# A change to a kernel

A Trainium2 kernel in raw Bass. Each change is traced through the code before it is run; then its result is given, and at the end why.

## The inputs

From the reference program:

~~~python
kernel_name = 'mk_vit_tower_cls_d1_tok_img256_r4_dd69ae'
~~~

The reference program's inputs, by name, type and shape:

~~~text
x: float32 [16, 3, 64, 64]
cls_tok: float32 [1, 1, 64]
L0_tok_ln1_g: float32 [192]
L0_tok_ln1_b: float32 [192]
L0_tok_W1: float32 [192, 64]
L0_tok_b1: float32 [64]
L0_tok_ln2_g: float32 [64]
L0_tok_ln2_b: float32 [64]
L0_tok_Wp1: float32 [64, 64]
L0_tok_bp1: float32 [64]
L0_tok_lnp_g: float32 [64]
L0_tok_lnp_b: float32 [64]
L0_tok_Wp2: float32 [64, 64]
L0_tok_bp2: float32 [64]
L0_attn_Wq: float32 [64, 64]
L0_attn_Wk: float32 [64, 64]
L0_attn_Wv: float32 [64, 64]
L0_attn_bias_table: float32 [1023, 8]
L0_attn_ln_gamma: float32 [64]
L0_attn_ln_beta: float32 [64]
L0_ffn_attention_mask: float32 [8, 1, 1, 1024]
L0_ffn_wr: float32 [64, 1]
L0_ffn_br: float32 [1]
L0_ffn_w1: float32 [64, 256]
L0_ffn_b1: float32 [256]
L0_ffn_w2: float32 [256, 64]
L0_ffn_b2: float32 [64]
~~~

## The kernel

This version passes the check below. Parts that the changes do not touch are left out, as marked.

~~~python
from contextlib import ExitStack
import numpy as np
import concourse.bass as bass
from concourse import mybir
F32 = mybir.dt.float32
BF16 = mybir.dt.bfloat16
I32 = mybir.dt.int32
ALU = mybir.AluOpType
ACT = mybir.ActivationFunctionType
AX = mybir.AxisListType.X
B, J, E, H, D = 16, 64, 64, 8, 8
NP = B // 2
S = 3 * J + 1
PF = 192
PK = PF // 2
NT = 8
HID = 256
U = S + 2 * J
KEEP = int(0.5 * S) - 1
ROUNDS = (KEEP + 7) // 8
SPARE = 8 * ROUNDS - KEEP
TAKEN = -3.0e38
G = 4
GC = 2 * S
BT = (5, 3, 6, 2)
CB = (5, 3, 6, 2)
RB = (4, 7, 1, 0)
UB = ((5, 7), (3, 1), (6, 0))
WB = 4
FB = (2, 4)
MB, XB = (0, 6, 2, 0), {2: 5, 3: 6}
PAIRS = 2 * G
SLOTS = 4
KB, QB, VB = (4, 4), (2, 5), (1, 0)
NC = NP // 2
HG = H // 2
SB, TB = ((2, 3), (6, 7)), 4
PVB = (1, 0, 1, 0)
TABLE = [(0, 0), (1, 0), (0, 1), (1, 1)]
TURN_BANK = {(0, 0): 6, (0, 1): 7, (1, 0): 5, (1, 1): 3}
LN_EXP = "natural_log_exp_and_others"
EPS = 1e-5
CONST = [("cent", 128), ("same_head", 128), ("headmask", HG), ("half", 2)]
TOKW = [("wp1", 64), ("wp2", 64), ("b1", 1), ("bp1", 1), ("bp2", 1), ("cls", 1), ("g2", 1), ("b2", 1),
        ("g3", 1), ("b3", 1), ("a_gamma", 1), ("a_beta", 1), ("ffn_b2", 1)]
ATTW = [("wp2_bd", 128), ("wq_bd", 128), ("wk_bd", 128), ("wv_bd", 128), ("wv", 64), ("wv_pair", 128)]
FFNW = [("ffn_w1", 256), ("ffn_w2", 128), ("ffn_b1", 2), ("wr_rows", NP * 32)]
def columns(fields):
    at, out = 0, {}
    for name, n in fields:
        out[name] = (at, at + n)
        at += n
    return out, at
def row_of(p):
    return 32 * (p % 4) + 2 * (p // 4)
def bc(ap, axis, n):
    shape = list(ap.shape)
    return ap.unsqueeze(axis).broadcast_to(shape[:axis] + [n] + shape[axis:])
def build(nc, patches_tm, w1_pack, identity, const, tokw, attw, ffnw, toeplitz, table_cls,
          vx_start, br, out):
    with ExitStack() as ctx:
        def sb(name, *shape, dtype=F32):
            return ctx.enter_context(nc.sbuf_tensor(name, list(shape), dtype))
        def sem(name):
            return ctx.enter_context(nc.semaphore(name))
        banks = ctx.enter_context(nc.psum_tensor("bank", [128, 8, 512], F32))
        bank = [banks[:, i, :] for i in range(8)]
        ptm = sb("ptm", 128, NT, PF)
        pfm = sb("pfm", PK, 2, 2, 2, 256)
        w1p = sb("w1p", PK, 2 * E + 4)
        idn = sb("idn", 128, 128)
        cst = sb("cst", 128, columns(CONST)[1])
        tkw = sb("tkw", 128, columns(TOKW)[1])
        atw = sb("atw", 128, columns(ATTW)[1])
        ffw = sb("ffw", 128, columns(FFNW)[1])
        toep = sb("toep", 128, 4, U)
        tcls = sb("tcls", 128, 2, H)
        br_col = sb("br_col", 128, 1)
        def view(tile, fields, name):
            a, b = columns(fields)[0][name]
            return tile[:, a:b]
        ident, cent, half = idn[:, :], view(cst, CONST, "cent"), view(cst, CONST, "half")
        w1 = w1p[:, 0:2 * E].rearrange("p (c f) -> p c f", c=2)
        warm = sb("warm", 128, 512, dtype=BF16)
        eps = sb("eps", 128, 1)
        inv_pf = sb("inv_pf", PK, PK)
        one = sb("one", 128, 1)
        same = sb("same", 128, 128)
        same_image = same[:, :]
        gw = sb("gw", PK, 2, E)
# ... lines 91 to 158 left out
        cfac0 = sb("cfac0", 128, 2, H)
        cfac = sb("cfac", 128, 2, H)
        cterm = sb("cterm", 128, 2, H, D)
        tb = sb("tb", 128, 2, B, E)
        zz = sb("zz", 128, G, 2, S)
        zq = sb("zq", 128, G, GC)
        rstd = sb("rstd", 128, G, GC)
        zr = sb("zr", 128, G, 2, S)
        h2 = sb("h2", 128, G, 2, S)
        x2 = sb("x2", 128, G, GC)
        xh = sb("xh", 128, G, GC)
        gl = sb("gl", 128, 2 * SLOTS, GC)
        wts = sb("wts", 128, S + SPARE)
        cur = sb("cur", 128, 2, S + SPARE)
        top8 = sb("top8", 128, ROUNDS, 8)
        mw = sb("mw", 128, S)
        yb = zz[:, :, :, :].rearrange("p g a q -> p g (a q)")
        yw = zr[:, :, :, :].rearrange("p g a q -> p g (a q)")
        res = zq
        names = """
            in_w1 in_tokw in_tm0 in_tm1 turned_psum pfm_ready in_ident in_const in_attw in_toep in_ffnw in_br
            set_pool in_vx gw_ready colmean_ready gwc_ready gwf_ready wg_ready wg_bd_ready wp2s_ready
            wp2c_ready raw0_psum raw0_ready c0_psum c0_ready c23_psum c23_ready raw1_psum raw1_ready
            c1_psum c1_ready neg_ready cap_ready csq_ready csv_psum rsc_ready xclsT_ready cls_psum
            cls_qkv qm_ready hbias_ready hbc_ready st_ready st_d_ready st_v_ready ln_done rs1_ready
# ... lines 184 to 191 left out
            mx_ready rden_ready bT_psum zz_ready zc_psum hc_psum zq_ready hq_ready
            zvar_psum hvar_psum zrs_ready hrs_ready zr_ready h2_ready x2_ready xh_ready xh_psum wts_psum
            wts_ready top_ready rep_ready mw_ready mwb_psum
            f1_psum gl_ready f2_psum yb_ready yw_ready res01_ready res23_ready out_done
        """.split()
# ... lines 197 to 199 left out
        def _(sp):
            sp.dma_start(w1p[:, :], w1_pack).then_inc(s["in_w1"], 16)
            sp.dma_start(ptm[:, 0:2, :], patches_tm[:, 0:2, :]).then_inc(s["in_tm0"], 16)
            sp.dma_start(ptm[:, 4:6, :], patches_tm[:, 4:6, :]).then_inc(s["in_tm1"], 16)
            sp.wait_ge(s["in_tm0"], 32)
            sp.wait_ge(s["in_tm1"], 32)
            sp.dma_start(atw[:, :], attw).then_inc(s["in_attw"], 16)
            sp.dma_start(toep[:, :, :], toeplitz).then_inc(s["in_toep"], 16)
            sp.dma_start(tcls[:, :, :], table_cls).then_inc(s["in_toep"], 16)
            sp.dma_start(cst[:, :], const).then_inc(s["in_const"], 16)
            sp.dma_start(vx[:, :, :, :, :].rearrange("p a b t c -> p (a b t c)"), vx_start).then_inc(s["in_vx"], 16)
            sp.dma_start(ffw[:, :], ffnw).then_inc(s["in_ffnw"], 16)
            sp.dma_start(br_col[:, :], br.unsqueeze(0).broadcast_to([128, 1])).then_inc(s["in_br"], 16)
            for g in (0, 2, 1, 3):
                if g < 2:
                    sp.wait_ge(s["res01_ready"], g + 1)
                else:
                    sp.wait_ge(s["res23_ready"], g - 1)
                sp.dma_start(out[:, g, :], res[:, g, :]).then_inc(s["out_done"], 16)
            sp.wait_ge(s["out_done"], 16 * G)
        @block.gpsimd
        def _(pool):
            pool.memset(warm[:, :], 1.0).then_inc(s["set_pool"], 1)
            pool.memset(inv_pf[:, :], 1.0 / PF).then_inc(s["set_pool"], 1)
            pool.memset(eps[:, :], EPS).then_inc(s["set_pool"], 1)
            pool.memset(one[:, :], 1.0).then_inc(s["set_pool"], 1)
            pool.memset(same[:, :], 0.0).then_inc(s["set_pool"], 1)
            pool.memset(wg_bd[:, :], 0.0).then_inc(s["set_pool"], 1)
            pool.memset(wp2c_bd[:, :], 0.0).then_inc(s["set_pool"], 1)
            pool.memset(wts[:, S:], -TAKEN).then_inc(s["set_pool"], 1)
            pool.memset(mx0[:, :, :, :, 1].rearrange("p c g h -> p (c g h)"), 0.0).then_inc(s["set_pool"], 1)
            pool.wait_ge(s["set_pool"], 9)
            for i in range(2):
                r = slice(64 * i, 64 * i + 64)
                pool.memset(same[r, r], 1.0).then_inc(s["set_pool"], 1)
            pool.wait_ge(s["xclsT_ready"], 1)
            def relative_tokens(a):
                pool.wait_ge(s["xT_ready"], a + 1)
                pool.tensor_scalar(xTm[:, 4 * a:4 * a + 4, :], xT[:, 4 * a:4 * a + 4, :], xclsT[:, 0:1], None,
                                   ALU.subtract).then_inc(s["xTm_ready"], 1)
            relative_tokens(0)
            pool.wait_ge(s["cfac_ready"], 2)
            pool.wait_ge(s["cls_qkv"], 3)
            for t, n in ((0, 128), (1, J + 1)):
# ... lines 244 to 247 left out
            for h in (0, 1):
                pool.tensor_scalar(k_h[:, 4:8, h, :], kT[:, 256:512].rearrange("p (a j) -> p a j", a=4),
                                   view(cst, CONST, "headmask")[:, h:h + 1], None, ALU.mult)\
                    .then_inc(s["kh1_ready"], 1)
            pool.wait_ge(s["cterm_ready"], 2)
            for n, (t, g) in enumerate(TABLE):
                rows_t = 128 if t == 0 else J + 1
                if n == 2:
                    pool.wait_ge(s["cq_e_ready"], 2)
# ... lines 257 to 264 left out
            for g in range(G):
                pool.wait_ge(s["x2_ready"], g + 1)
                pool.tensor_tensor(xh[:, g, :], x2[:, g, :], h2[:, g].rearrange("p a q -> p (a q)"),
                                   ALU.add).then_inc(s["xh_ready"], 1)
            pool.wait_ge(s["xh_ready"], 2)
# ... lines 270 to 273 left out
        def _(act):
# ... lines 275 to 280 left out
            cols = (slice(0, 256), slice(256, 512))
            def inverse_std(dst, mid, src, scale, done):
                act.activation(mid, src, ACT.Ln, bias=eps[:, :], scale=scale).then_inc(s["ln_done"], 1)
                lns[0] += 1
                act.wait_ge(s["ln_done"], lns[0])
                return act.activation(dst, mid, ACT.Exp, scale=-0.5).then_inc(s[done], 1)
            act.wait_ge(s["set_pool"], 4)
            def patches_out(a, c):
                act.wait_ge(s["turned_psum"], (1, 2, 4, 3)[2 * a + c])
                act.activation(pfm[:, a, c].rearrange("p t n -> p (t n)"), bank[TURN_BANK[a, c]][0:PK, :], ACT.Copy)\
                    .then_inc(s["pfm_ready"], 1)
            def patch_std(a):
                act.wait_ge(s["st_v_ready"], a + 1)
                inverse_std(rs1[:, 4 * a:4 * a + 4], lnv[:, 4 * a:4 * a + 4], st_v[:, 4 * a:4 * a + 4], 1.0 / PF,
                            "rs1_ready")
            def square2(a):
                act.wait_ge(s["ys_ready"], a + 1)
                act.wait_ge(s["c0_ready"], 1)
                act.activation(sq[:, cols[a]], ys[:, cols[a]], ACT.Square, bias=ccol[:, 0:1])\
                    .then_inc(s["sq2_ready"], 1)
            def square3(a):
                act.wait_ge(s["z_psum"], a + 1)
                act.wait_ge(s["c1_ready"], 1)
                act.activation(sq[:, cols[a]], bank[2 + a][:, 0:256], ACT.Square, bias=ccol[:, 1:2])\
                    .then_inc(s["sq3_ready"], 1)
            def square4(a):
                act.wait_ge(s["h_psum"], a + 1)
                act.activation(sq[:, cols[a]], bank[4 + a][:, 0:256], ACT.Square, bias=ccol[:, 2:3])\
                    .then_inc(s["sq4_ready"], 1)
            def std2(a):
                act.wait_ge(s["var2_psum"], a + 1)
                inverse_std(rt[:, cols[a]], rt[:, cols[a]], bank[2 + a][:, 0:256], 1.0 / E, "rs2_ready")
            def std3(a):
                act.wait_ge(s["var3_psum"], a + 1)
                inverse_std(rt[:, cols[a]], rt[:, cols[a]], bank[4 + a][:, 0:256], 1.0 / E, "rs3_ready")
            def std4(a):
                act.wait_ge(s["var4_psum"], a + 1)
                inverse_std(rt[:, cols[a]], rt[:, cols[a]], bank[2 - 2 * a][:, 0:256], 1.0 / E,
                            "rs4_ready")
            def sigmoid_exp(a):
                act.wait_ge(s["zk_ready"], a + 1)
                act.wait_ge(s["neg_ready"], 2)
                act.activation(sg[:, cols[a]], zk[:, cols[a]], ACT.Exp, bias=neg_b3[:, :]).then_inc(s["e1_ready"], 1)
            def sigmoid_ln(a):
                act.wait_ge(s["e1_ready"], a + 1)
                act.activation(sg[:, cols[a]], sg[:, cols[a]], ACT.Ln, bias=one[:, :]).then_inc(s["l1_ready"], 1)
            def sigmoid_end(a):
                act.wait_ge(s["l1_ready"], a + 1)
                act.activation(sg[:, cols[a]], sg[:, cols[a]], ACT.Exp, scale=-1.0).then_inc(s["sig_ready"], 1)
# ... lines 330 to 355 left out
            def keys(a):
                act.wait_ge(s["k_psum"], a + 1)
                act.wait_ge(s["cls_qkv"], 2)
                act.activation(kT[:, 256 * a:256 * a + 256], bank[KB[a]][:, 0:256], ACT.Identity, bias=neg_kcls[:, :])\
                    .then_inc(s["kT_ready"], 1)
            def queries():
                act.wait_ge(s["q_psum"], 2)
                act.activation(qT[:, 4:8, :].rearrange("p a j -> p (a j)"), bank[QB[1]][:, 0:256],
                               ACT.Copy, scale=E ** -0.5).then_inc(s["q1_ready"], 1)
            def head_keys(a, heads):
                act.wait_ge(s["kT_ready"], a + 1)
                act.wait_ge(s["in_const"], 16)
                for h in heads:
                    act.activation(k_h[:, 4 * a:4 * a + 4, h, :],
                                   kT[:, 256 * a:256 * a + 256].rearrange("p (a j) -> p a j", a=4), ACT.Copy,
                                   scale=view(cst, CONST, "headmask")[:, h:h + 1])\
                        .then_inc(s["kh0_ready" if a == 0 else "kh1_ready"], 1)
            def values_out(a):
                act.wait_ge(s["v_psum"], a + 1)
                act.wait_ge(s["in_vx"], 16)
                act.activation(vx[0:64, 4 * a:4 * a + 4, :, 0::2, 0:D].rearrange("p a b t d -> p (a b) t d"),
                               bank[VB[a]][0:64, 0:256].rearrange("p (a t d) -> p a t d", t=2, d=D), ACT.Copy)\
                    .then_inc(s["vx_ready"], 1)
            def exps(c, g):
                act.wait_ge(s["ein_ready"], 2 * c + g + 1)
                if c:
                    act.wait_ge(s["eT_psum"], 2 * c + g - 1)
                act.activation(e[:, g, :], e_in[:, g].rearrange("p h k -> p (h k)"), ACT.Exp)\
                    .then_inc(s["e_ready"], 1)
            def table_out(n):
                t, g = TABLE[n]
                rows_t = 128 if t == 0 else J + 1
                act.wait_ge(s["tb_psum"], n + 1)
                act.activation(tb[0:rows_t, t, :, 32 * g:32 * g + 32],
                               bank[5][0:rows_t, :].rearrange("p (a f) -> p a f", a=B), ACT.Copy)\
                    .then_inc(s["tb0_ready"], 1)
            def weights_out(c, g):
                act.wait_ge(s["eT_psum"], 2 * c + g + 1)
                if c:
                    act.wait_ge(s["pv_psum"], 2 * c + g - 1)
                t = bank[SB[1][1] if (c, g) == (NC - 1, 1) else TB]
                act.activation(eT[:, g].rearrange("p a n -> p (a n)"), t[:, :], ACT.Copy)\
                    .then_inc(s["eT_ready"], 1)
            def class_key_exp(c):
                act.wait_ge(s["mx_ready"], c + 1)
                act.activation(ec[:, c].rearrange("p i (g h) -> p i g h", g=2),
                               mx[:, c].rearrange("p g (i h) -> p i g h", i=2), ACT.Exp, scale=-1.0)\
                    .then_inc(s["ec_ready"], 1)
            def softmax_part_out(c):
                act.wait_ge(s["pvT_psum"], c + 1)
                act.activation(pvT[:, 2 * c:2 * c + 2, :],
                               bank[PVB[c]][:, 256:256 + 2 * J].rearrange("p (a j) -> p a j", a=2), ACT.Copy)\
                    .then_inc(s["pvT_ready"], 1)
            def residual_rows_out():
                act.wait_ge(s["hf_psum"], 1)
                act.wait_ge(s["hbias_ready"], 1)
                act.activation(hb[:, :, 0:J], bank[7][:, :].rearrange("p (a j) -> p a j", a=NP), ACT.Identity,
                               bias=hbias[:, :]).then_inc(s["hb_ready"], 1)
            def values_rows_out():
                act.wait_ge(s["vt_psum"], 1)
                act.activation(vT[:, :, :], bank[1][:, :].rearrange("p (a j) -> p a j", a=NP), ACT.Copy)\
                    .then_inc(s["vT_ready"], 1)
            def class_query_exp():
                act.wait_ge(s["cq_in_ready"], 1)
                act.activation(cq_e[:, :, :], cq_in[:, :, :], ACT.Exp).then_inc(s["cq_e_ready"], 1)
                act.activation(cq_c[:, :], cq_m[:, :], ACT.Exp, scale=-1.0).then_inc(s["cq_e_ready"], 1)
# ... lines 422 to 459 left out
            def squares(name, g):
                act.wait_ge(s["zc_psum" if name == "z" else "hc_psum"], g + 1)
                act.activation(zq[:, g, :], bank[CB[g]][:, 0:GC], ACT.Square)\
                    .then_inc(s["zq_ready" if name == "z" else "hq_ready"], 1)
            def inverse_stds(name, g):
                act.wait_ge(s["zvar_psum" if name == "z" else "hvar_psum"], g + 1)
                inverse_std(rstd[:, g, :], rstd[:, g, :], bank[RB[g]][:, 0:GC], 1.0 / E,
                            "zrs_ready" if name == "z" else "hrs_ready")
            squares("z", 0)
            softmax_part_out(2)
# ... lines 470 to 486 left out
            b1 = view(ffw, FFNW, "ffn_b1")
            def ffn_out(g):
                act.wait_ge(s["f2_psum"], 2 * g + 2)
                act.activation(yb[:, g, :], bank[FB[g % 2]][:, 0:GC], ACT.Identity, bias=view(tkw, TOKW, "ffn_b2"))\
                    .then_inc(s["yb_ready"], 1)
            for m in range(PAIRS):
                act.wait_ge(s["f1_psum"], m + 1)
                if m >= SLOTS:
                    act.wait_ge(s["f2_psum"], m - SLOTS + 1)
                for t in range(2):
                    act.activation(gl[:, 2 * (m % SLOTS) + t, :], bank[UB[m % 3][t]][:, 0:GC], ACT.Gelu_apprx_tanh,
                                   bias=b1[:, m % 2:m % 2 + 1]).then_inc(s["gl_ready"], 1)
                if m >= 3 and m % 2:
                    ffn_out((m - 3) // 2)
            ffn_out(G - 1)
        @block.vector
        def _(dve):
            dve.wait_ge(s["in_w1"], 16)
            for c in range(2):
                dve.tensor_scalar(gw[:, c, :], w1[:, c, :], w1p[:, 2 * E + c:2 * E + c + 1], None, ALU.mult)\
                    .then_inc(s["gw_ready"], 1)
            dve.wait_ge(s["colmean_ready"], 1)
            dve.tensor_tensor(gwc[:, :, :], gw[:, :, :], bc(bank[0][0:PK, 0:E], 1, 2), ALU.subtract)\
                .then_inc(s["gwc_ready"], 1)
            dve.wait_ge(s["gwc_ready"], 1)
# ... lines 512 to 517 left out
            def second_weights():
                dve.wait_ge(s["in_tokw"], 16)
                dve.tensor_scalar(wg[:, :], view(tkw, TOKW, "wp1"), view(tkw, TOKW, "g2"), None, ALU.mult, ALU.add,
                                  accum_out=wgs[:, :]).then_inc(s["wg_ready"], 1)
            def second_weights_diagonal():
                dve.wait_ge(s["wg_ready"], 1)
                dve.wait_ge(s["set_pool"], 6)
                for i in range(2):
                    r = slice(64 * i, 64 * i + 64)
                    dve.scalar_tensor_tensor(wg_bd[r, r], wgs[r, :].broadcast_to([64, E]), -1.0 / E, wg[r, :],
                                             ALU.mult, ALU.add).then_inc(s["wg_bd_ready"], 1)
            def third_weights():
                dve.tensor_reduce(wp2s[:, :], view(tkw, TOKW, "wp2"), AX, ALU.add).then_inc(s["wp2s_ready"], 1)
                dve.wait_ge(s["wp2s_ready"], 1)
                dve.wait_ge(s["set_pool"], 8)
                for i in range(2):
                    r = slice(64 * i, 64 * i + 64)
                    dve.scalar_tensor_tensor(wp2c_bd[r, r], wp2s[r, :].broadcast_to([64, E]), -1.0 / E,
                                             view(tkw, TOKW, "wp2")[r, :], ALU.mult, ALU.add)\
                        .then_inc(s["wp2c_ready"], 1)
            def first_shift_sum():
                dve.wait_ge(s["in_tokw"], 16)
                dve.wait_ge(s["raw0_psum"], 1)
                dve.tensor_tensor(raw[:, 0:1], bank[1][:, 0:1], view(tkw, TOKW, "b1"), ALU.add)\
                    .then_inc(s["raw0_ready"], 1)
            def first_shift():
                dve.wait_ge(s["c0_psum"], 1)
                dve.wait_ge(s["raw0_ready"], 1)
                dve.scalar_tensor_tensor(ccol[:, 0:1], bank[1][:, 4:5], -1.0 / E, raw[:, 0:1], ALU.mult, ALU.add)\
                    .then_inc(s["c0_ready"], 1)
            def second_shift_sum():
                dve.wait_ge(s["raw1_psum"], 1)
                dve.tensor_tensor(raw[:, 1:2], bank[1][:, 8:9], view(tkw, TOKW, "bp1"), ALU.add)\
                    .then_inc(s["raw1_ready"], 1)
            def second_shift():
                dve.wait_ge(s["c1_psum"], 1)
                dve.wait_ge(s["raw1_ready"], 1)
                dve.scalar_tensor_tensor(ccol[:, 1:2], bank[1][:, 5:6], -1.0 / E, raw[:, 1:2], ALU.mult, ALU.add)\
                    .then_inc(s["c1_ready"], 1)
            def third_shift():
                a0 = columns(TOKW)[0]["bp2"][0]
                dve.wait_ge(s["c23_psum"], 1)
                dve.scalar_tensor_tensor(ccol[:, 2:4], bank[0][:, 64:66], -1.0 / E, tkw[:, a0:a0 + 2],
                                         ALU.mult, ALU.add).then_inc(s["c23_ready"], 1)
            def small_columns():
                dve.tensor_scalar(neg_g3[:, :], view(tkw, TOKW, "g3"), -1.0, None, ALU.mult).then_inc(s["neg_ready"], 1)
                dve.tensor_scalar(neg_b3[:, :], b3, -1.0, None, ALU.mult).then_inc(s["neg_ready"], 1)
                dve.tensor_scalar(cap[:, :], b3, 60.0, None, ALU.add).then_inc(s["cap_ready"], 1)
                dve.tensor_tensor(hbias[:, :], view(tkw, TOKW, "bp2"), view(tkw, TOKW, "a_beta"), ALU.add)\
                    .then_inc(s["hbias_ready"], 1)
                dve.tensor_scalar(hb[:, :, J], view(tkw, TOKW, "cls").broadcast_to([128, NP]),
                                  view(tkw, TOKW, "a_beta"), None, ALU.add).then_inc(s["hbc_ready"], 1)
            def first_out(a):
                dve.wait_ge(s["u_psum"], a + 1)
                dve.tensor_copy(us[:, cols[a]], bank[2 + a][:, 0:256]).then_inc(s["us_ready"], 1)
            def patch_stats_load(a):
                dve.wait_ge(s["in_tm0" if a == 0 else "in_tm1"], 32)
                for t in range(4 * a, 4 * a + 4):
                    dve.bn_stats(st[:, t, :], ptm[:, t, :]).then_inc(s["st_ready"], 1)
# ... lines 577 to 586 left out
            def scaled(a):
                dve.wait_ge(s["us_ready"], a + 1)
                dve.wait_ge(s["r1_psum"], a + 1)
                dve.tensor_tensor(ys[:, cols[a]], us[:, cols[a]], bank[4 + a][:, 0:256], ALU.mult)\
                    .then_inc(s["ys_ready"], 1)
            def normal2(a):
                dve.wait_ge(s["rs2_ready"], a + 1)
                dve.scalar_tensor_tensor(y2[:, cols[a]], ys[:, cols[a]], ccol[:, 0:1], rt[:, cols[a]],
                                         ALU.add, ALU.mult).then_inc(s["y2_ready"], 1)
# ... lines 596 to 604 left out
            def silu(a):
                dve.wait_ge(s["zp_ready"], a + 1)
                dve.wait_ge(s["sig_ready"], a + 1)
                dve.tensor_tensor(h1T[:, cols[a]], zp[:, cols[a]], sg[:, cols[a]], ALU.mult)\
                    .then_inc(s["h1_ready"], 1)
            def normal4(a):
                dve.wait_ge(s["rs4_ready"], a + 1)
                dve.scalar_tensor_tensor(xT[:, 4 * a:4 * a + 4, :].rearrange("p a j -> p (a j)"),
                                         bank[4 + a][:, 0:256], ccol[:, 2:3], rt[:, cols[a]],
                                         ALU.add, ALU.mult).then_inc(s["xT_ready"], 1)
            def fold_out(i):
                dve.wait_ge(s["fold_psum"], 2 - i)
                src = bank[6 + i][:, 0:2 * S].rearrange("p (b q) -> p b q", b=2)
                dve.tensor_copy(rT[:, 2 * i:2 * i + 2, :], src).then_inc(s["rT_ready"], 1)
            patch_stats_load(0)
            patch_stats_end(0)
# ... lines 621 to 642 left out
            dve.wait_ge(s["cls_psum"], 1)
            dve.tensor_scalar(qcls[:, :], bank[1][:, 16:17], E ** -0.5, None, ALU.mult).then_inc(s["cls_qkv"], 1)
            dve.tensor_scalar(neg_kcls[:, :], bank[1][:, 17:18], -1.0, None, ALU.mult).then_inc(s["cls_qkv"], 1)
            dve.tensor_copy(vcls[:, :], bank[1][:, 64:128]).then_inc(s["cls_qkv"], 1)
            normal3(1)
# ... lines 648 to 652 left out
            dve.wait_ge(s["cls_qkv"], 2)
            dve.tensor_scalar(qcls_m[:, :], view(cst, CONST, "same_head"), qcls[:, :], None, ALU.mult)\
                .then_inc(s["qm_ready"], 1)
            normal4(0)
            def queries():
                dve.wait_ge(s["q_psum"], 1)
                dve.tensor_scalar(qT[:, 0:4, :].rearrange("p a j -> p (a j)"), bank[QB[0]][:, 0:256],
                                  E ** -0.5, None, ALU.mult).then_inc(s["q0_ready"], 1)
            def head_keys(h):
                dve.wait_ge(s["kT_ready"], 1)
                dve.tensor_scalar(k_h[:, 0:4, h, :], kT[:, 0:256].rearrange("p (a j) -> p a j", a=4),
                                  view(cst, CONST, "headmask")[:, h:h + 1], None, ALU.mult).then_inc(s["kh0_ready"], 1)
            def class_query():
                dve.wait_ge(s["cq_psum"], 1)
                dve.tensor_reduce(cq_m0[:, :], bank[0][:, :].rearrange("p (a j) -> p a j", a=NP), AX, ALU.max)\
                    .then_inc(s["cq_mx"], 1)
                dve.wait_ge(s["cq_mx"], 1)
                dve.tensor_scalar(cq_m[:, :], cq_m0[:, :], 0.0, None, ALU.max).then_inc(s["cq_mx"], 1)
                dve.wait_ge(s["cq_mx"], 2)
                dve.tensor_tensor(cq_in[:, :, :], bank[0][:, :].rearrange("p (a j) -> p a j", a=NP),
# ... lines 673 to 681 left out
            def class_query_end():
                dve.wait_ge(s["cq_v_ready"], 1)
                dve.tensor_reduce(cq_n[:, :], cq_v[:, :, :], AX, ALU.add).then_inc(s["cq_n_ready"], 1)
                dve.wait_ge(s["cq_r_ready"], 1)
                dve.wait_ge(s["cq_n_ready"], 1)
                dve.tensor_tensor(cq_o[:, :], cq_n[:, :], cq_r[:, :], ALU.mult).then_inc(s["cq_o_ready"], 1)
            def softmax_in(c):
                sc = [banks[:, SB[g][0]:SB[g][0] + 2, 0:256].rearrange("p i (h k) -> p i h k", k=J)
                      for g in range(2)]
                dve.wait_ge(s["s_psum"], c + 1)
                for g in range(2):
                    dve.tensor_reduce(mx0[:, c, g, :, 0].rearrange("p (i h) -> p i h", i=2), sc[g], AX, ALU.max).then_inc(s["mx0_ready"], 1)
                dve.wait_ge(s["mx0_ready"], 2 * c + 2)
                dve.wait_ge(s["set_pool"], 9)
                dve.tensor_reduce(mx[:, c], mx0[:, c], AX, ALU.max).then_inc(s["mx_ready"], 1)
                dve.wait_ge(s["mx_ready"], c + 1)
                for g in range(2):
                    if c:
                        dve.wait_ge(s["e_ready"], 2 * c + g - 1)
                    dve.tensor_tensor(e_in[:, g].rearrange("p (i h) k -> p i h k", i=2), sc[g],
                                      bc(mx[:, c, g, :].rearrange("p (i h) -> p i h", i=2), 3, J), ALU.subtract)\
                        .then_inc(s["ein_ready"], 1)
            def normalise(c):
                pv = bank[PVB[c]][:, 0:144].rearrange("p (n d) -> p n d", d=D + 1)
                dve.wait_ge(s["pv_psum"], 2 * c + 2)
                dve.wait_ge(s["ec_ready"], c + 1)
# ... lines 708 to 714 left out
            def values_out(a):
                dve.wait_ge(s["v_psum"], a + 1)
                dve.wait_ge(s["in_vx"], 16)
                dve.tensor_copy(vx[64:128, 4 * a:4 * a + 4, :, 1::2, 0:D].rearrange("p a b t d -> p (a b) t d"),
                                bank[VB[a]][64:128, 0:256].rearrange("p (a t d) -> p a t d", t=2, d=D))\
                    .then_inc(s["vx2_ready"], 1)
# ... lines 721 to 740 left out
            def add_parts(g):
                dve.wait_ge(s["pvT_ready"], g + 1)
                dve.wait_ge(s["bT_psum"], g + 1)
                src = bank[BT[g]][:, 0:GC].rearrange("p (a q) -> p a q", a=2)
                for a in range(2):
                    dve.tensor_tensor(zz[:, g, a, 1:S].rearrange("p (c j) -> p c j", c=3),
                                      src[:, a, 1:S].rearrange("p (c j) -> p c j", c=3),
                                      bc(pvT[:, 2 * g + a, :], 1, 3), ALU.add).then_inc(s["zz_ready"], 1)
                dve.tensor_tensor(zz[:, g, :, 0], src[:, :, 0], cq_o[:, 2 * g:2 * g + 2], ALU.add)\
                    .then_inc(s["zz_ready"], 1)
            dve.wait_ge(s["cq_o_ready"], 1)
# ... lines 752 to 771 left out
            def norm(g):
                dve.wait_ge(s["hrs_ready"], g + 1)
                dve.tensor_tensor(x2[:, g, :], bank[CB[g]][:, 0:GC], rstd[:, g, :], ALU.mult)\
                    .then_inc(s["x2_ready"], 1)
            residual(0)
            residual(1)
            residual(2)
            residual(3)
            norm(0)
            norm(1)
            norm(2)
            norm(3)
            dve.wait_ge(s["wts_psum"], 1)
            dve.wait_ge(s["in_br"], 16)
            dve.tensor_scalar(wts[:, 0:S], bank[WB][:, 0:S], br_col[:, :], None, ALU.add)\
                .then_inc(s["wts_ready"], 1)
            dve.wait_ge(s["wts_ready"], 1)
            for r in range(ROUNDS):
                src = wts[:, :] if r == 0 else cur[:, r % 2, :]
                dve.max(top8[:, r, :], src).then_inc(s["top_ready"], 1)
                dve.wait_ge(s["top_ready"], r + 1)
                dve.match_replace(cur[:, (r + 1) % 2, :], top8[:, r, :], src, TAKEN).then_inc(s["rep_ready"], 1)
                dve.wait_ge(s["rep_ready"], r + 1)
            chosen = cur[:, ROUNDS % 2, :]
            dve.scalar_tensor_tensor(mw[:, :], chosen[:, 0:S], TAKEN, wts[:, 0:S], ALU.is_equal, ALU.mult)\
                .then_inc(s["mw_ready"], 1)
            def weighted(g):
                dve.wait_ge(s["yb_ready"], g + 1)
                dve.wait_ge(s["mwb_psum"], g + 1)
                dve.tensor_tensor(zr[:, g, :, :], zz[:, g, :, :], banks[:, MB[g]:MB[g] + 2, 0:S], ALU.mult)\
                    .then_inc(s["yw_ready"], 1)
            def result(g):
                dve.wait_ge(s["yw_ready"], g + 1)
                dve.wait_ge(s["xh_psum"], g - 1)
                dve.tensor_tensor(res[:, g, :], yw[:, g, :], bank[XB[g]][:, 0:GC], ALU.add)\
                    .then_inc(s["res23_ready"], 1)
            weighted(0)
# ... lines 809 to 814 left out
        def _(pe):
            pe.wait_ge(s["set_pool"], 1)
            def keep_busy(free, n):
                for _ in range(n):
                    pe.matmul(bank[free][:, :], warm[:, 0:128], warm[:, :], start=True, stop=True)
            def turn_patches(a, c):
                pe.wait_ge(s["in_tm0" if a == 0 else "in_tm1"], 32)
                pe.wait_ge(s["in_ident"], 16)
                for t in range(2):
# ... lines 824 to 827 left out
            def patch_mean():
                pe.wait_ge(s["set_pool"], 2)
                pe.wait_ge(s["gw_ready"], 2)
                for c in range(2):
                    last = pe.matmul(bank[0][0:PK, 0:E], inv_pf[:, :], gw[:, c, :], start=(c == 0), stop=(c == 1))
                last.then_inc(s["colmean_ready"], 1)
            def first_shift_raw():
                for t in range(2):
                    for c in range(2):
                        last = pe.matmul(bank[1][64 * t:64 * t + 64, 0:1], w1[:, c, :],
                                         w1p[:, 2 * E + 2 + c:2 * E + 3 + c], start=(c == 0), stop=(c == 1))
                last.then_inc(s["raw0_psum"], 1)
            def class_means():
                a0 = columns(TOKW)[0]["bp2"][0]
                pe.wait_ge(s["in_tokw"], 16)
                pe.wait_ge(s["set_pool"], 11)
                pe.wait_ge(s["gwc_ready"], 1)
                pe.matmul(bank[0][:, 64:66], same_image, tkw[:, a0:a0 + 2], start=True, stop=True)\
                    .then_inc(s["c23_psum"], 1)
            def first_shift_mean():
                pe.wait_ge(s["set_pool"], 11)
                pe.wait_ge(s["raw0_ready"], 1)
                pe.matmul(bank[1][:, 4:5], same_image, raw[:, 0:1], start=True, stop=True).then_inc(s["c0_psum"], 1)
            def second_shift_raw():
                pe.wait_ge(s["c0_ready"], 1)
                for t in range(2):
                    r = slice(64 * t, 64 * t + 64)
                    last = pe.matmul(bank[1][r, 8:9], view(tkw, TOKW, "wp1")[r, :], view(tkw, TOKW, "b2")[r, :],
                                     start=True, stop=True)
                last.then_inc(s["raw1_psum"], 1)
            def second_shift_mean():
                pe.wait_ge(s["raw1_ready"], 1)
                pe.wait_ge(s["c0_ready"], 1)
                pe.matmul(bank[1][:, 5:6], same_image, raw[:, 1:2], start=True, stop=True).then_inc(s["c1_psum"], 1)
            def class_variance():
                pe.wait_ge(s["csq_ready"], 1)
                pe.matmul(bank[0][:, 8:9], same_image, csq[:, :], start=True, stop=True).then_inc(s["csv_psum"], 1)
            def class_projections():
                pe.wait_ge(s["xclsT_ready"], 1)
                pe.wait_ge(s["c1_ready"], 1)
                pe.wait_ge(s["in_attw"], 16)
                for i, w in enumerate(("wq_bd", "wk_bd")):
                    pe.matmul(bank[1][:, 16 + i:17 + i], view(atw, ATTW, w), xclsT[:, :], start=True, stop=True)
                pe.matmul(bank[1][:, 64:128], xclsT[0:64, :].broadcast_to([64, 128]),
                          view(atw, ATTW, "wv")[0:64, :], start=True, stop=True).then_inc(s["cls_psum"], 1)
            def class_sums(t, bs):
                n = (128, J + 1)[t]
                pe.wait_ge(s["cls_qkv"], 3)
                pe.wait_ge(s["rT_ready"], 2 if 0 in bs else 1)
                pe.wait_ge(s["in_const"], 16)
                for b in bs:
                    last = pe.matmul(bank[1][0:n, 32 + 8 * t + 2 * b:34 + 8 * t + 2 * b], rT[:, b, 128 * t:128 * t + n],
                                     half, start=True, stop=True)
                if t:
                    last.then_inc(s["rsum_psum"], 1)
# ... lines 883 to 897 left out
            def variance2(a):
                pe.wait_ge(s["us_ready"], a + 1)
                pe.wait_ge(s["sq2_ready"], a + 1)
                pe.matmul(bank[2 + a][:, 0:256], same_image, sq[:, 256 * a:256 * a + 256], start=True, stop=True)\
                    .then_inc(s["var2_psum"], 1)
            def project2(a):
                pe.wait_ge(s["wg_bd_ready"], 2)
                pe.wait_ge(s["y2_ready"], a + 1)
                pe.matmul(bank[2 + a][:, 0:256], wg_bd[:, :], y2[:, 256 * a:256 * a + 256], start=True, stop=True)\
                    .then_inc(s["z_psum"], 1)
            def variance3(a):
                pe.wait_ge(s["ys_ready"], a + 1)
                pe.wait_ge(s["sq3_ready"], a + 1)
                pe.matmul(bank[4 + a][:, 0:256], same_image, sq[:, 256 * a:256 * a + 256], start=True, stop=True)\
                    .then_inc(s["var3_psum"], 1)
            def project3(a):
                pe.wait_ge(s["wp2c_ready"], 2)
                pe.wait_ge(s["h1_ready"], a + 1)
                pe.matmul(bank[4 + a][:, 0:256], wp2c_bd[:, :], h1T[:, 256 * a:256 * a + 256], start=True, stop=True)\
                    .then_inc(s["h_psum"], 1)
# ... lines 918 to 934 left out
            def queries(a):
                pe.wait_ge(s["xT_ready"], a + 1)
                pe.matmul(bank[QB[a]][:, 0:256], view(atw, ATTW, "wq_bd"),
                          xT[:, 4 * a:4 * a + 4, :].rearrange("p a j -> p (a j)"), start=True, stop=True)\
                    .then_inc(s["q_psum"], 1)
# ... lines 940 to 1009 left out
            def values_rows():
                pe.wait_ge(s["xTm_ready"], 2)
                pe.wait_ge(s["vx_ready"], 1)
                pe.wait_ge(s["vx2_ready"], 1)
                pe.matmul(bank[1][:, :], view(atw, ATTW, "wv_bd"), xTm[:, :, :].rearrange("p a j -> p (a j)"),
                          start=True, stop=True).then_inc(s["vt_psum"], 1)
            def class_query():
                pe.wait_ge(s["qm_ready"], 1)
# ... lines 1018 to 1074 left out
            def softmax_turn(c):
                pe.wait_ge(s["o_ready"], c + 1)
                pe.transpose(bank[PVB[c]][:, 256:384], o[:, c, :], ident).then_inc(s["pvT_psum"], 1)
# ... lines 1078 to 1092 left out
            def table_turn(g):
# ... lines 1094 to 1096 left out
                else:
                    pe.wait_ge(s["ein_ready"], 8 if g == 2 else 7)
                for a in range(2):
                    b = 2 * (2 * g + a)
# ... lines 1101 to 1142 left out
            def centre(name, g):
# ... lines 1144 to 1149 left out
                pe.matmul(bank[CB[g]][:, 0:GC], cent, src, start=True, stop=True)\
                    .then_inc(s["zc_psum" if name == "z" else "hc_psum"], 1)
            def variance(name, g):
                pe.wait_ge(s["zq_ready" if name == "z" else "hq_ready"], g + 1)
                if name == "z":
                    if g < 2:
                        pe.wait_ge(s["eT_ready"], 7 + g)
                    else:
                        pe.wait_ge(s["pvT_ready"], 1 + g)
                pe.matmul(bank[RB[g]][:, 0:GC], same_image, zq[:, g, :], start=True, stop=True)\
                    .then_inc(s["zvar_psum" if name == "z" else "hvar_psum"], 1)
            centre("z", 0)
            table_turn(3)
# ... lines 1163 to 1178 left out
            def up(m):
                g, c = m // 2, m % 2
                if m < 3:
                    pe.wait_ge(s["hrs_ready"], 2 + m)
                    pe.wait_ge(s["x2_ready"], 1 + m)
                else:
                    pe.wait_ge(s["x2_ready"], g + 1)
                    pe.wait_ge(s["gl_ready"], 2 * (m - 2))
                for t in range(2):
                    r = slice(64 * t, 64 * t + 64)
                    last = pe.matmul(bank[UB[m % 3][t]][:, 0:GC],
                                     view(ffw, FFNW, "ffn_w1")[r, 128 * c:128 * c + 128], x2[r, g, :],
                                     start=True, stop=True)
                last.then_inc(s["f1_psum"], 1)
            def down(m):
                g, c = m // 2, m % 2
                pe.wait_ge(s["gl_ready"], 2 * m + 2)
                if m == 0:
                    pe.wait_ge(s["x2_ready"], 4)
                elif m == 2:
                    pe.wait_ge(s["wts_ready"], 1)
                elif c == 0:
                    pe.wait_ge(s["yb_ready"], g - 1)
                for t in range(2):
                    last = pe.matmul(bank[FB[g % 2]][64 * t:64 * t + 64, 0:GC],
                                     view(ffw, FFNW, "ffn_w2")[:, 64 * c:64 * c + 64],
                                     gl[:, 2 * (m % SLOTS) + t, :], start=(c == 0), stop=(c == 1))
                last.then_inc(s["f2_psum"], 1)
            def route(g):
                pe.wait_ge(s["x2_ready"], g + 1)
                for p in (2 * g, 2 * g + 1):
                    r = slice(32 * (p % 4), 32 * (p % 4) + 32)
                    last = pe.matmul(bank[WB][r, 0:S], view(ffw, FFNW, "wr_rows")[:, 32 * p:32 * p + 32],
                                     x2[:, g, S * (p % 2):S * (p % 2) + S], start=(p < 4), stop=(p >= 4))
                return last
            pe.wait_ge(s["in_ffnw"], 16)
            route(0)
            variance("h", 3)
            route(1)
            up(0)
            route(2)
            route(3).then_inc(s["wts_psum"], 1)
            up(1)
            up(2)
            up(3)
            down(0)
            down(1)
            up(4)
            up(5)
            down(2)
            down(3)
            up(6)
            up(7)
            down(4)
            down(5)
            down(6)
            def spread_weights(g):
                if g == 0:
                    pe.wait_ge(s["mw_ready"], 1)
                    pe.wait_ge(s["gl_ready"], 4 * G)
                elif g == 2:
                    pe.wait_ge(s["yb_ready"], 3)
                elif g == 3:
                    pe.wait_ge(s["yw_ready"], 1)
                for a in range(2):
                    strip = 32 * ((2 * g + a) % 4)
                    for t in range(2):
                        r = row_of(2 * g + a) + t
                        last = pe.matmul(bank[MB[g] + a][64 * t:64 * t + 64, 0:S],
                                         ident[strip:strip + 32, r:r + 1].broadcast_to([32, 64]),
                                         mw[strip:strip + 32, :], start=True, stop=True)
                last.then_inc(s["mwb_psum"], 1)
            def old_sum(g):
                pe.wait_ge(s["xh_ready"], g + 1)
                if g == 2:
                    pe.wait_ge(s["gl_ready"], 4 * G - 2)
                else:
                    pe.wait_ge(s["yw_ready"], 2)
                pe.matmul(bank[XB[g]][:, 0:GC], ident, xh[:, g, :], start=True, stop=True).then_inc(s["xh_psum"], 1)
            old_sum(2)
            spread_weights(0)
            spread_weights(1)
            down(7)
            spread_weights(2)
            spread_weights(3)
            old_sum(3)
def _lay_out(x, cls_tok, w):
    P = 8
    pt = x.reshape(4, 2, 2, 3, P, P, P, P)
    pt = pt.transpose(1, 4, 6, 0, 2, 5, 7, 3)
    ptm = np.ascontiguousarray(pt).reshape(128, NT, PF)
    col = lambda a: a.reshape(2, PK).T
    w1_pack = np.concatenate([w["L0_tok_W1"].reshape(2, PK, E).transpose(1, 0, 2).reshape(PK, 2 * E),
                              col(w["L0_tok_ln1_g"]), col(w["L0_tok_ln1_b"])], axis=1)
    twice = lambda a: np.concatenate([a.reshape(E, -1)] * 2, axis=0)
    def diag(a):
        out = np.zeros((128, 2 * a.shape[1]), np.float32)
        out[0:64, 0:a.shape[1]] = a
        out[64:128, a.shape[1]:] = a
        return out
    const = {"cent": np.kron(np.eye(2), np.eye(64) - 1.0 / 64),
             "same_head": np.kron(np.eye(16), np.ones((8, 8))),
             "headmask": np.tile(np.kron(np.eye(HG), np.ones((D, 1))), (4, 1)),
             "half": np.kron(np.eye(2), np.ones((64, 1)))}
    tokw = {"wp1": twice(w["L0_tok_Wp1"]), "wp2": twice(w["L0_tok_Wp2"]),
            "b1": twice(w["L0_tok_b1"]), "bp1": twice(w["L0_tok_bp1"]), "cls": twice(cls_tok.reshape(-1)), "g2": twice(w["L0_tok_ln2_g"]),
            "b2": twice(w["L0_tok_ln2_b"]), "g3": twice(w["L0_tok_lnp_g"]), "b3": twice(w["L0_tok_lnp_b"]),
            "bp2": twice(w["L0_tok_bp2"]), "a_gamma": twice(w["L0_attn_ln_gamma"]),
            "a_beta": twice(w["L0_attn_ln_beta"]), "ffn_b2": twice(w["L0_ffn_b2"])}
    wv_pair = np.zeros((2, E, 2, 4, 2, D), np.float32)
    for t in range(2):
        wv_pair[t, :, :, :, t, :] = w["L0_attn_Wv"].T.reshape(E, 4, 2, D).transpose(0, 2, 1, 3)
    wv_pair = wv_pair.reshape(128, 128)
    wr_rows = np.zeros((2, E, NP, 32), np.float32)
    for b in range(B):
        wr_rows[b % 2, :, b // 2, row_of(b // 2) % 32 + b % 2] = w["L0_ffn_wr"][:, 0]
    wr_rows = wr_rows.reshape(128, NP * 32)
    attw = {"wp2_bd": diag(w["L0_tok_Wp2"]), "wq_bd": diag(w["L0_attn_Wq"].T), "wk_bd": diag(w["L0_attn_Wk"].T),
            "wv_bd": diag(w["L0_attn_Wv"].T), "wv": twice(w["L0_attn_Wv"].T), "wv_pair": wv_pair}
    ffnw = {"ffn_w1": twice(w["L0_ffn_w1"]),
            "ffn_w2": w["L0_ffn_w2"].reshape(2, 128, E).transpose(1, 0, 2).reshape(128, 2 * E),
            "ffn_b1": w["L0_ffn_b1"].reshape(2, 128).T, "wr_rows": wr_rows}
    pack = lambda fields, d: np.concatenate([d[n] for n, _ in fields], axis=1).astype(np.float32)
    table = w["L0_attn_bias_table"]
    at = np.arange(U)[None, :] + (J - 1) - np.arange(J)[:, None]
    toep = table[at].reshape(J, U, 4, 2).transpose(3, 0, 2, 1).reshape(128, 4, U)
    tc = np.zeros((2, 128, H), np.float32)
    tc[0] = table[S - 1:S + 127]
    tc[1, 0:J + 1] = table[S + 127:S + 3 * J]
    vx0 = np.zeros((2, 64, NP, 4, 2, 2, D + 1), np.float32)
    for h in range(2):
        vx0[h, :, :, :, :, h, D] = 1.0
    return {"vx_start": vx0.reshape(128, -1), "patches_tm": ptm, "w1_pack": w1_pack, "const": pack(CONST, const),
            "identity": np.eye(128, dtype=np.float32), "tokw": pack(TOKW, tokw), "attw": pack(ATTW, attw), "ffnw": pack(FFNW, ffnw),
            "toeplitz": toep, "table_cls": tc.transpose(1, 0, 2),
            "br": w["L0_ffn_br"]}
def kernel(**inputs):
    import concourse.bacc as bacc
    from concourse.bass_utils import run_bass_kernel_spmd
    w = {k: np.asarray(v) for k, v in inputs.items()}
    arrays = {k: np.ascontiguousarray(v) for k, v in _lay_out(w["x"], w["cls_tok"], w).items()}
    nc = bacc.Bacc("TRN2", target_bir_lowering=False, num_devices=1)
    args = {k: nc.dram_tensor(k, a.shape, F32, kind="ExternalInput").ap() for k, a in arrays.items()}
    out = nc.dram_tensor("out", (128, G, GC), F32, kind="ExternalOutput").ap()
    build(nc, out=out, **args)
    got = run_bass_kernel_spmd(nc, [arrays], core_ids=[0]).results[0]["out"]
    return np.ascontiguousarray(got.reshape(2, E, NP, S).transpose(2, 0, 3, 1).reshape(B, S, E))
~~~

## The check

Each version is built for the chip and then run in the instruction-level simulator with its race detector on. The run must end, and the outputs must be finite and agree with the reference within bounds. A version can fail by a data race, a semaphore race, a deadlock, NaN or inf, wrong values, a read of memory that it has not written, or a refusal by the build. The simulator fills memory that was never written with NaN and refuses most reads of bytes that still belong to an earlier tile.

## Change 1, to the kernel above

~~~diff
--- before.py
+++ after.py
@@ -75,7 +75,7 @@
         ffw = sb("ffw", 128, columns(FFNW)[1])
         toep = sb("toep", 128, 4, U)
         tcls = sb("tcls", 128, 2, H)
-        br_col = sb("br_col", 128, 1)
+        br_row = sb("br_row", 1, S + SPARE)
         def view(tile, fields, name):
             a, b = columns(fields)[0][name]
             return tile[:, a:b]
@@ -168,7 +168,7 @@
         x2 = sb("x2", 128, G, GC)
         xh = sb("xh", 128, G, GC)
         gl = sb("gl", 128, 2 * SLOTS, GC)
-        wts = sb("wts", 128, S + SPARE)
+        wts = sb("wts", 128, S)
         cur = sb("cur", 128, 2, S + SPARE)
         top8 = sb("top8", 128, ROUNDS, 8)
         mw = sb("mw", 128, S)
@@ -209,7 +209,7 @@
             sp.dma_start(cst[:, :], const).then_inc(s["in_const"], 16)
             sp.dma_start(vx[:, :, :, :, :].rearrange("p a b t c -> p (a b t c)"), vx_start).then_inc(s["in_vx"], 16)
             sp.dma_start(ffw[:, :], ffnw).then_inc(s["in_ffnw"], 16)
-            sp.dma_start(br_col[:, :], br.unsqueeze(0).broadcast_to([128, 1])).then_inc(s["in_br"], 16)
+            sp.dma_start(br_row[:, :], br).then_inc(s["in_br"], 16)
             for g in (0, 2, 1, 3):
                 if g < 2:
                     sp.wait_ge(s["res01_ready"], g + 1)
@@ -226,9 +226,8 @@
             pool.memset(same[:, :], 0.0).then_inc(s["set_pool"], 1)
             pool.memset(wg_bd[:, :], 0.0).then_inc(s["set_pool"], 1)
             pool.memset(wp2c_bd[:, :], 0.0).then_inc(s["set_pool"], 1)
-            pool.memset(wts[:, S:], -TAKEN).then_inc(s["set_pool"], 1)
             pool.memset(mx0[:, :, :, :, 1].rearrange("p c g h -> p (c g h)"), 0.0).then_inc(s["set_pool"], 1)
-            pool.wait_ge(s["set_pool"], 9)
+            pool.wait_ge(s["set_pool"], 8)
             for i in range(2):
                 r = slice(64 * i, 64 * i + 64)
                 pool.memset(same[r, r], 1.0).then_inc(s["set_pool"], 1)
@@ -496,6 +495,9 @@
                 for t in range(2):
                     act.activation(gl[:, 2 * (m % SLOTS) + t, :], bank[UB[m % 3][t]][:, 0:GC], ACT.Gelu_apprx_tanh,
                                    bias=b1[:, m % 2:m % 2 + 1]).then_inc(s["gl_ready"], 1)
+                if m == 1:
+                    act.wait_ge(s["wts_psum"], 1)
+                    act.activation(wts[:, 0:S], bank[WB][:, 0:S], ACT.Copy).then_inc(s["wts_ready"], 1)
                 if m >= 3 and m % 2:
                     ffn_out((m - 3) // 2)
             ffn_out(G - 1)
@@ -529,7 +531,7 @@
             def third_weights():
                 dve.tensor_reduce(wp2s[:, :], view(tkw, TOKW, "wp2"), AX, ALU.add).then_inc(s["wp2s_ready"], 1)
                 dve.wait_ge(s["wp2s_ready"], 1)
-                dve.wait_ge(s["set_pool"], 8)
+                dve.wait_ge(s["set_pool"], 7)
                 for i in range(2):
                     r = slice(64 * i, 64 * i + 64)
                     dve.scalar_tensor_tensor(wp2c_bd[r, r], wp2s[r, :].broadcast_to([64, E]), -1.0 / E,
@@ -692,7 +694,7 @@
                 for g in range(2):
                     dve.tensor_reduce(mx0[:, c, g, :, 0].rearrange("p (i h) -> p i h", i=2), sc[g], AX, ALU.max).then_inc(s["mx0_ready"], 1)
                 dve.wait_ge(s["mx0_ready"], 2 * c + 2)
-                dve.wait_ge(s["set_pool"], 9)
+                dve.wait_ge(s["set_pool"], 8)
                 dve.tensor_reduce(mx[:, c], mx0[:, c], AX, ALU.max).then_inc(s["mx_ready"], 1)
                 dve.wait_ge(s["mx_ready"], c + 1)
                 for g in range(2):
@@ -782,17 +784,14 @@
             norm(2)
             norm(3)
             dve.wait_ge(s["wts_psum"], 1)
-            dve.wait_ge(s["in_br"], 16)
-            dve.tensor_scalar(wts[:, 0:S], bank[WB][:, 0:S], br_col[:, :], None, ALU.add)\
-                .then_inc(s["wts_ready"], 1)
-            dve.wait_ge(s["wts_ready"], 1)
             for r in range(ROUNDS):
-                src = wts[:, :] if r == 0 else cur[:, r % 2, :]
+                src = bank[WB][:, 0:S + SPARE] if r == 0 else cur[:, r % 2, :]
                 dve.max(top8[:, r, :], src).then_inc(s["top_ready"], 1)
                 dve.wait_ge(s["top_ready"], r + 1)
                 dve.match_replace(cur[:, (r + 1) % 2, :], top8[:, r, :], src, TAKEN).then_inc(s["rep_ready"], 1)
                 dve.wait_ge(s["rep_ready"], r + 1)
             chosen = cur[:, ROUNDS % 2, :]
+            dve.wait_ge(s["wts_ready"], 1)
             dve.scalar_tensor_tensor(mw[:, :], chosen[:, 0:S], TAKEN, wts[:, 0:S], ALU.is_equal, ALU.mult)\
                 .then_inc(s["mw_ready"], 1)
             def weighted(g):
@@ -840,12 +839,12 @@
             def class_means():
                 a0 = columns(TOKW)[0]["bp2"][0]
                 pe.wait_ge(s["in_tokw"], 16)
-                pe.wait_ge(s["set_pool"], 11)
+                pe.wait_ge(s["set_pool"], 10)
                 pe.wait_ge(s["gwc_ready"], 1)
                 pe.matmul(bank[0][:, 64:66], same_image, tkw[:, a0:a0 + 2], start=True, stop=True)\
                     .then_inc(s["c23_psum"], 1)
             def first_shift_mean():
-                pe.wait_ge(s["set_pool"], 11)
+                pe.wait_ge(s["set_pool"], 10)
                 pe.wait_ge(s["raw0_ready"], 1)
                 pe.matmul(bank[1][:, 4:5], same_image, raw[:, 0:1], start=True, stop=True).then_inc(s["c0_psum"], 1)
             def second_shift_raw():
@@ -1197,6 +1196,7 @@
                     pe.wait_ge(s["x2_ready"], 4)
                 elif m == 2:
                     pe.wait_ge(s["wts_ready"], 1)
+                    pe.wait_ge(s["rep_ready"], 1)
                 elif c == 0:
                     pe.wait_ge(s["yb_ready"], g - 1)
                 for t in range(2):
@@ -1209,9 +1209,15 @@
                 for p in (2 * g, 2 * g + 1):
                     r = slice(32 * (p % 4), 32 * (p % 4) + 32)
                     last = pe.matmul(bank[WB][r, 0:S], view(ffw, FFNW, "wr_rows")[:, 32 * p:32 * p + 32],
-                                     x2[:, g, S * (p % 2):S * (p % 2) + S], start=(p < 4), stop=(p >= 4))
+                                     x2[:, g, S * (p % 2):S * (p % 2) + S], start=False, stop=(p >= 4))
                 return last
+            def route_shift():
+                pe.wait_ge(s["in_br"], 16)
+                pe.wait_ge(s["hrs_ready"], 1)
+                pe.matmul(bank[WB][:, 0:S + SPARE], one[0:1, 0:1].broadcast_to([1, 128]), br_row[:, :],
+                          start=True, stop=False)
             pe.wait_ge(s["in_ffnw"], 16)
+            route_shift()
             route(0)
             variance("h", 3)
             route(1)
@@ -1255,12 +1261,12 @@
                 else:
                     pe.wait_ge(s["yw_ready"], 2)
                 pe.matmul(bank[XB[g]][:, 0:GC], ident, xh[:, g, :], start=True, stop=True).then_inc(s["xh_psum"], 1)
-            old_sum(2)
+            down(7)
             spread_weights(0)
             spread_weights(1)
-            down(7)
             spread_weights(2)
             spread_weights(3)
+            old_sum(2)
             old_sum(3)
 def _lay_out(x, cls_tok, w):
     P = 8
@@ -1311,7 +1317,7 @@
     return {"vx_start": vx0.reshape(128, -1), "patches_tm": ptm, "w1_pack": w1_pack, "const": pack(CONST, const),
             "identity": np.eye(128, dtype=np.float32), "tokw": pack(TOKW, tokw), "attw": pack(ATTW, attw), "ffnw": pack(FFNW, ffnw),
             "toeplitz": toep, "table_cls": tc.transpose(1, 0, 2),
-            "br": w["L0_ffn_br"]}
+            "br": np.concatenate([np.repeat(w["L0_ffn_br"], S), np.full(SPARE, -TAKEN, np.float32)]).reshape(1, -1)}
 def kernel(**inputs):
     import concourse.bacc as bacc
     from concourse.bass_utils import run_bass_kernel_spmd
~~~

### Trace

1. The diff, hunk by hunk.
   - `br_col` [128,1] becomes `br_row` [1, S+SPARE]; `wts` shrinks to [128, S].
   - The SP load now fills `br_row` from `br`; semaphore `in_br`.
   - The Pool memset of `wts[:, S:]` goes. `set_pool` waits move: Pool 9→8, `third_weights` 8→7, `softmax_in` 9→8, the two PE means 11→10.
   - ACT gains, after gelu m=1, a copy of bank 4 into `wts`, incrementing `wts_ready`.
   - DVE loses the bias add; round 0 of the selection reads `bank[WB][:, 0:S + SPARE]`; the `wts_ready` wait moves before `mw`.
   - PE `down(2)` gains `rep_ready` ≥ 1; `route` uses `start=False`; `route_shift` is added before `route(0)`.
   - At the tail `down(7)` moves before `spread_weights(0)`, and `old_sum(2)` moves after `spread_weights(3)`.
   - The host array `br` becomes (1, S+SPARE).

2. Constants. S = 3·64+1 = 193, KEEP = 96−1 = 95, ROUNDS = 102//8 = 12, SPARE = 96−95 = 1. The selection width is 194. The host builds 193 copies of br plus one value 3.0e38, reshaped to (1,194) in fp32. `br_row` is [1,194], so the DMA shapes agree. `br_row` adds 776 bytes per partition, while `br_col` and the spare `wts` column give back 8. Growth is small; the total cannot be formed.

3. `set_pool` recount. The Pool memsets are now warm 1, inv_pf 2, eps 3, one 4, same 5, wg_bd 6, wp2c_bd 7, mx0 8, then two `same` blocks to 10. `second_weights_diagonal` waits 6, which is wg_bd. `third_weights` waits 7, which is wp2c_bd. `softmax_in` waits 8, which is mx0. ACT's 4 still covers eps and one. The PE means wait 10, all blocks of `same`. Can 7 arrive with wp2c_bd unfinished? One queue feeds all increments, and each Q7 core handles instructions in order, so the seventh all-core completion is the seventh memset's. Every printed number matches its producer.

4. `route_shift`, operands. lhsT is `one[0:1, 0:1].broadcast_to([1, 128])`, rhs is `br_row[:, :]`: K=1 on partition 0 for both, M=128, N=194, all fp32, output 776 bytes of one 2 KiB bank. A zero-step stationary operand already appears in `spread_weights`. `one` was written by Pool's fourth memset; the PE's printed `class_means` and `first_shift_mean` waits of 10 cover it. `br_row` is covered by `pe.wait_ge(s["in_br"], 16)`, and only one DMA increments `in_br`. The product 1.0·3.0e38 is below the fp32 maximum, so no inf arises.

5. `route_shift`, bank 4's previous owner. `RB[0]` = 4, so `variance("h", 0)` wrote it and ACT's Ln in `inverse_stds("h", 0)` read it. `pe.wait_ge(s["hrs_ready"], 1)` follows that Ln, because the Exp carrying the increment is behind the `ln_done` wait. Formerly `x2_ready` ≥ 1 supplied this; now the new wait does. `BT` and `CB` name no bank 4. That write is ordered.

6. Accumulation. `start=True` on 128 partitions clears bank 4's bits in all four quadrants and sets columns 0–193. First trip, p=0: rows 0–31, columns 0–192, `start=False`, so it adds. Middle trip, p=4: rows 0–31 again, adds. Last, p=7: rows 96–127, adds. Between the routes PE issues only `variance("h", 3)` into bank 0 and `up(0)` into banks 5 and 7, so no other `first_mm` touches bank 4. Each useful row is br plus its dot plus zeros, matching the old sum. Column 193 holds 3.0e38 in every row and is never written with `stop=True`. Does that matter? The Trainium skill states on its PSUM page that `last_mm` acts as 0x0 and that hardware allows a synchronised read of a partial sum, so on the chip the value is readable.

7. Round 0 on DVE. `dve.wait_ge(s["wts_psum"], 1)` follows the p=7 matmul, and matmuls finish in program order, so all of bank 4 is final. `max` has one PSUM input; `match_replace` has the same PSUM input and `top8` in SBUF, with outputs in SBUF. Only one tensor is in PSUM, reads are fp32, and the output width is 194, equal to `cur`'s. Round 0 takes 3.0e38 plus seven real values; round 11 writes `cur[:, 0]`, and `chosen` is `cur[:, 0]`. The total is 96 picks, 95 of them real, as before. The old spare came from the memset; the new one comes from `br_row`.

8. `wts`. ACT copies 193 columns after `wts_psum`; DVE multiplies after `wts_ready` ≥ 1. The copied values are the ones the selection saw. The whole tile is written before its only printed reader.

9. Can ACT and DVE read bank 4 at the same moment? Both wait only `wts_psum` ≥ 1, so no semaphore orders ACT's copy against DVE's `max` and `match_replace`. The skill's PSUM page counts simultaneous reads of one bank and quadrant by two engines as a collision. As a memory race there is no write, so either order gives the same bytes. For overlap in time: DVE has finished `norm(3)` before `route(3)` can run, so it starts at once; two 194-column instructions take roughly (120+194)/0.96 ≈ 330 ns each plus semaphore time. ACT must first see `f1_psum` ≥ 2 from `up(1)`, issued after `route(3)`, then run two gelus of 386 columns at 0.833 ns per column, each above 450 ns. The copy thus begins about a microsecond or more after `wts_psum`, behind DVE's round 0. Overlap is unlikely but rests on timing, so the hazard stays open as a risk.

10. Bank 4's next writer. `down(2)` has g=1, bank `FB[1]` = 4. It waits `wts_ready` ≥ 1 (ACT's read done) and `rep_ready` ≥ 1 (round 0's `match_replace` done, itself behind `top_ready` ≥ 1). Both readers are covered.

11. Deadlock around the copy. ACT at m=1 needs `wts_psum`, which PE gives before `up(1)`. `route(3)` needs `x2_ready` 4, from DVE, which needs `hrs_ready` 4, from ACT work before the gelu loop. `up(4)` needs `gl_ready` 4, and `down(2)` needs the copy and DVE round 0; neither needs later PE work. No cycle.

12. The tail. `down(7)` waits `gl_ready` 16, the count `spread_weights(0)` already required. It writes bank 4 in the group begun by `down(6)`. Spreads use banks 0,1 / 6,7 / 2,3 / 0,1 with unchanged waits. `old_sum(2)` writes bank 5 after `gl_ready` 14, the m=6 reads. Its increment feeds `result(2)` (`xh_psum` ≥ 1); ahead of it now stands `spread_weights(3)`, which needs `yw_ready` ≥ 1 from `weighted(0)`, the first DVE call printed. `spread_weights(2)` needs `yb_ready` 3, available after `down(5)`. `old_sum(3)` keeps `yw_ready` ≥ 2 for bank 6. DVE's later call order is left out, but nothing printed makes `weighted(0)` depend on `old_sum(2)`.

13. Weighing. No certain fault was found. Values, accumulation bits, counts and bank hand-overs agree. The riskiest new access is ACT's copy of bank 4 beside DVE's round 0 reads; both are reads, `up(1)` plus two gelus hold ACT back, and the later overwrite is closed by `pe.wait_ge(s["rep_ready"], 1)` with the `wts_ready` wait. A strict bank-conflict detector would be the likeliest way to fail. The forecast is a pass.

Verdict before the run: it passes the check (chance of passing: 69 in 100).

### Result

The version failed with a data race.

~~~text
PsumBankConflict: PSUM bank conflict (core 0): Activation READ(bank) and the earlier DVE READ(bank) both use PSUM bank 4, partitions 0-31, and nothing orders them: the earlier instruction is DVE instruction #141 and engine Activation is only synchronized with DVE instructions through #139.
Prior Instruction I-666 : DVE MatchReplace wait:S[top_ready]>=1 out=[dt.float32@cur_set+194:[[388, 128], [1, 194]]] in=[dt.float32@top8_set:[[96, 128], [1, 8]], dt.float32@bank_set+2048:[[4096, 128], [1, 194]]] imm_value=-3e+38  update:S[rep_ready]++1
Current Instruction I-361 : ACT Activation wait:S[wts_psum]>=1 out=[dt.float32@wts_set:[[193, 128], [1, 193]]] in=[dt.float32@bank_set+2048:[[4096, 128], [1, 193]], 0, 1, 0] func=ActivationFunctionType.Copy  update:S[wts_ready]++1
~~~

## Trying a fix

Step 9 found it: the Activation read I-361, the copy into `wts`, waits only for `wts_psum`; the DVE read I-666, DVE #141, is round 0's `match_replace` on bank 4. Activation's knowledge of DVE ends at #139. The copy must wait for `rep_ready` ≥ 1.

~~~diff
--- before.py
+++ after.py
@@ -498,4 +498,5 @@
                 if m == 1:
                     act.wait_ge(s["wts_psum"], 1)
+                    act.wait_ge(s["rep_ready"], 1)
                     act.activation(wts[:, 0:S], bank[WB][:, 0:S], ACT.Copy).then_inc(s["wts_ready"], 1)
                 if m >= 3 and m % 2:
~~~

`rep_ready` ≥ 1 follows round 0's `match_replace`, itself behind `top_ready` ≥ 1, so both DVE reads of bank 4 precede the copy. DVE's rounds need no gelu and no copy, and DVE awaits `wts_ready` only after them, so no cycle forms. Later `rep_ready` increments follow the counted one. The remaining risk is a second fault in the reordered tail or the 3.0e38 column, which this stop could have hidden. Chance of passing: 87 in 100.

The patched version passed the check.

The run confirms the order that the patch adds, and shows no second fault; the patched version was not run on a chip. The patch cures the fault: the copy now follows both round 0 reads. It gives up overlap of the copy and ACT's later gelus with round 0. Making DVE wait for `wts_ready` before round 0 would order the same accesses the other way round.

## Why change 1 failed

The deciding rule is on the Trainium skill's PSUM page: two engines may not use one PSUM bank and quadrant at once, reads included. Before the change only DVE's bias add read the routed sums in bank 4; the selection then worked on `wts` in SBUF, so no second reader had to be ordered.

On a chip, the Trainium skill says colliding reads raise an error and mostly return wrong data. Nothing in the failing code excludes that overlap; whether it would occur was not run.

The trace in hindsight. Step 9 set durations against the missing order it had found. The check faults a pair that nothing orders, so an estimate of elapsed time cannot close it. Step 13 let the estimate decide, although it named a strict detector as the likeliest way to fail.

The printed waits were enough: `wts_psum` on both sides, and no DVE increment after `norm(3)` on ACT's path to the copy. Step 10 had already shown that PE needed `wts_ready` and `rep_ready` separately, which says the two readers were independent.

Step 13's "No certain fault was found" is therefore false. Step 9's phrase "As a memory race there is no write" is true but beside the point for a PSUM bank. The overlap estimate itself was not timed.

To carry over. When a change lets a second engine read a PSUM bank in a quadrant that another engine also reads, look for a semaphore chain between the two readers, even if neither writes; a common producer wait or a timing estimate does not order them.
